# Hand-synchronised attention, layernorm and top-2 mixture-of-experts kernel with DRAM expert regions and software-pipelined engine loops

A Trainium2 kernel in raw Bass, reviewed for correctness before it was run.

## The reference

~~~python
import numpy as np
import jax
import jax.numpy as jnp
def _softmax(x, axis=-1):
    return jax.nn.softmax(x, axis=axis)
def _gelu(x):
    return jax.nn.gelu(x, approximate=True)
def _silu(x):
    return jax.nn.silu(x)
def _sigmoid(x):
    return jax.nn.sigmoid(x)
def _layernorm(x, axis=-1, eps=1e-05):
    m = jnp.mean(x, axis=axis, keepdims=True)
    v = jnp.var(x, axis=axis, keepdims=True)
    return (x - m) / jnp.sqrt(v + eps)
def _scatter_add(tgt, idx, src, axis=0):
    return tgt.at[idx].add(src)
def _segment_sum(src, seg, n):
    return jax.ops.segment_sum(src, seg, n)
kernel_name = 'mk_seq_postln_d1_jaxref_r8_9c6664'
def setup_inputs(seed: int=0):
    np.random.seed(seed)
    _w = jnp.asarray
    def _L0_attn_setup():
        import jax, jax.numpy as jnp
        import numpy as np
        DIM = 128
        key = jax.random.key(seed)
        kx, kw = jax.random.split(key)
        x = jax.random.normal(kx, (4, 256, DIM), dtype=jnp.float32)
        W_qkv = jax.random.normal(kw, (3 * DIM, DIM), dtype=jnp.float32) * DIM ** (-0.5)
        return {'x': x, 'W_qkv': W_qkv}
    _L0_attn_in = _L0_attn_setup()
    def _L0_ffn_setup():
        import jax, jax.numpy as jnp
        import numpy as np
        E, K, D, H = (8, 2, 128, 256)
        B, S = (1, 128)
        def _grouped_swiglu(x_sorted, counts, w1, w2, w3):
            if hasattr(jax.lax, 'ragged_dot'):
                gs = counts.astype(jnp.int32)
                h = jax.nn.silu(jax.lax.ragged_dot(x_sorted, w1, gs)) * jax.lax.ragged_dot(x_sorted, w3, gs)
                return jax.lax.ragged_dot(h, w2, gs)
            pos = jnp.arange(x_sorted.shape[0])
            eid = jnp.searchsorted(jnp.cumsum(counts), pos, side='right')
            out = jnp.zeros((x_sorted.shape[0], w2.shape[-1]), x_sorted.dtype)
            for e in range(w1.shape[0]):
                xm = jnp.where((eid == e)[:, None], x_sorted, 0.0)
                he = jax.nn.silu(xm @ w1[e]) * (xm @ w3[e])
                out = out + he @ w2[e]
            return out
        key = jax.random.key(seed)
        k0, k1, k2, k3, k4 = jax.random.split(key, 5)
        sD = 1.0 / np.sqrt(D)
        sH = 1.0 / np.sqrt(H)
        return {'hidden_states': jax.random.normal(k0, (B, S, D), jnp.float32), 'gate_w': jax.random.normal(k1, (E, D), jnp.float32) * sD, 'w1': jax.random.normal(k2, (E, D, H), jnp.float32) * sD, 'w2': jax.random.normal(k3, (E, H, D), jnp.float32) * sH, 'w3': jax.random.normal(k4, (E, D, H), jnp.float32) * sD}
    _L0_ffn_in = _L0_ffn_setup()
    _d = {'L0_attn_x': _L0_attn_in['x'], 'L0_attn_W_qkv': _L0_attn_in['W_qkv'], 'L0_ffn_gate_w': _L0_ffn_in['gate_w'], 'L0_ffn_w1': _L0_ffn_in['w1'], 'L0_ffn_w2': _L0_ffn_in['w2'], 'L0_ffn_w3': _L0_ffn_in['w3']}
    _x0 = _d['L0_attn_x']
    _d['L0_attn_x'] = jax.random.normal(jax.random.fold_in(jax.random.key(seed), 1), (32, 256, 128), dtype=_x0.dtype)
    del _x0
    return _d
def reference(L0_attn_x, L0_attn_W_qkv, L0_ffn_gate_w, L0_ffn_w1, L0_ffn_w2, L0_ffn_w3):
    def _L0_attn_ref(x, W_qkv):
        import jax, jax.numpy as jnp
        import numpy as np
        DIM = 128
        qkv = jnp.einsum('bnd,ed->bne', x, W_qkv)
        B, N, _ = qkv.shape
        qkv = qkv.reshape(B, N, 3, DIM).transpose(2, 0, 1, 3)
        q, k, v = (qkv[0], qkv[1], qkv[2])
        scale = DIM ** (-0.5)
        attn = jnp.einsum('bnd,bmd->bnm', q * scale, k)
        attn = jax.nn.softmax(attn, axis=-1)
        out = jnp.einsum('bnm,bmd->bnd', attn, v)
        return out
    def _L0_ffn_ref(hidden_states, gate_w, w1, w2, w3):
        import jax, jax.numpy as jnp
        import numpy as np
        E, K, D, H = (8, 2, 128, 256)
        B, S = (1, 128)
        def _grouped_swiglu(x_sorted, counts, w1, w2, w3):
            if hasattr(jax.lax, 'ragged_dot'):
                gs = counts.astype(jnp.int32)
                h = jax.nn.silu(jax.lax.ragged_dot(x_sorted, w1, gs)) * jax.lax.ragged_dot(x_sorted, w3, gs)
                return jax.lax.ragged_dot(h, w2, gs)
            pos = jnp.arange(x_sorted.shape[0])
            eid = jnp.searchsorted(jnp.cumsum(counts), pos, side='right')
            out = jnp.zeros((x_sorted.shape[0], w2.shape[-1]), x_sorted.dtype)
            for e in range(w1.shape[0]):
                xm = jnp.where((eid == e)[:, None], x_sorted, 0.0)
                he = jax.nn.silu(xm @ w1[e]) * (xm @ w3[e])
                out = out + he @ w2[e]
            return out
        x = hidden_states.reshape(-1, D)
        N = x.shape[0]
        scores = jax.nn.softmax(x @ gate_w.T, axis=-1)
        top_scores, sel = jax.lax.top_k(scores, K)
        sel_flat = sel.T.reshape(-1)
        scores_flat = top_scores.T.reshape(-1)
        order = jnp.argsort(sel_flat, stable=True)
        tok_sorted = order % N
        scores_sorted = scores_flat[order]
        counts = jnp.bincount(sel_flat, length=E)
        x_sorted = x[tok_sorted]
        y = _grouped_swiglu(x_sorted, counts, w1, w2, w3)
        weighted = y * scores_sorted[:, None]
        out = jnp.zeros((N, D), x.dtype).at[tok_sorted].add(weighted)
        return out.reshape(hidden_states.shape)
    x = L0_attn_x
    x = _layernorm(x + _L0_attn_ref(x, L0_attn_W_qkv), axis=-1)
    x = _layernorm(x + _L0_ffn_ref(x, L0_ffn_gate_w, L0_ffn_w1, L0_ffn_w2, L0_ffn_w3), axis=-1)
    return x
_drawn_inputs = setup_inputs
def setup_inputs(seed=0):
    import zlib
    import numpy as np
    out = dict(_drawn_inputs(seed))
    spreads = {}
    factors = {}
    for name, (base, spread) in spreads.items():
        noise = np.random.default_rng([zlib.crc32(name.encode()), seed]).standard_normal(out[name].shape)
        drawn = base * np.exp(spread * noise) if base else spread * noise
        out[name] = jnp.asarray(drawn.astype(out[name].dtype))
    for name, factor in factors.items():
        out[name] = (out[name] * factor).astype(out[name].dtype)
    return out
~~~

## The kernel

A first version; none has passed the check yet.

The kernel computes the whole post-layernorm block. It does attention with Wq and Wk folded into one matrix, then layernorm, top-2 routing over eight experts, SwiGLU experts, the weighted sum and a second layernorm. Tokens are scattered by rank into per-expert DRAM regions, padded to 128-row blocks and run as 136 blocks whose expert is read from a table at run time. Each engine runs its own software pipeline, with rolled loops of four steps per turn. Every hand-over between engines goes through counted semaphores.

~~~python
from contextlib import ExitStack
import concourse.bass as bass
from concourse import mybir
F32 = mybir.dt.float32
BF16 = mybir.dt.bfloat16
I32 = mybir.dt.int32
U32 = mybir.dt.uint32
ALU = mybir.AluOpType
ACT = mybir.ActivationFunctionType
X = mybir.AxisListType.X
P = 128
EPS = 1e-5
class At:
    def __init__(self, quarter, offset):
        self.quarter, self.offset = quarter, offset
    def __add__(self, n):
        return At(self.quarter, self.offset + n)
    def __sub__(self, n):
        return At(self.quarter, self.offset - n)
    @property
    def number(self):
        return self.quarter * 4 + self.offset
    @property
    def slot(self):
        return self.offset % 4
    @property
    def half(self):
        return self.offset % 2
    @property
    def turn(self):
        return self.quarter + self.offset // 4
    def valid(self, count):
        return not isinstance(self.quarter, int) or 0 <= self.number < count
def wait(engine, semaphore, value):
    if not isinstance(value, int) or value > 0:
        engine.wait_ge(semaphore, value)
def steps(engine, first_whole, last_whole, last, step):
    turns = (last_whole + 1 - first_whole) // 4
    for n in range(first_whole):
        step(At(0, n))
    with engine.Fori(0, turns) as turn:
        for n in range(4):
            step(At(turn, first_whole + n))
    for n in range(first_whole + 4 * turns, last + 1):
        step(At(0, n))
def attention_moe(nc, x, w_qkv, gate_w, w1, w2, w3, out):
    BATCHES, N, D = x.shape
    E, _, H = w1.shape
    C = N // P
    TILES = BATCHES * C
    TOKENS = BATCHES * N
    K = 2
    HC = H // P
    REGION = TOKENS + P
    DUMMY = E * REGION
    BLOCKS = -(-(TOKENS * K // P + E - 1) // 4) * 4
    ROW = D + 2
    SKIP = 2 * TOKENS
    SCALE = float(D) ** -0.5
    GROUP = 4
    GROUPS = TILES // GROUP
    assert D == P and N == 2 * P and H == 2 * P and BATCHES % 4 == 0
    x_tiles = x.rearrange("b (c p) d -> b p c d", p=P)
    out_groups = out.rearrange("b (c p) d -> p (b c) d", p=P)
    rows_dram = nc.dram_tensor("expert_rows", [DUMMY + P, ROW], F32, kind="Internal").ap()
    y_dram = nc.dram_tensor("expert_outputs", [2 * TOKENS, D], F32, kind="Internal").ap()
    y_groups = y_dram.rearrange("(t p k) d -> p t (k d)", p=P, k=K)
    with ExitStack() as ctx:
        def sb(name, shape, dt=F32):
            return ctx.enter_context(nc.sbuf_tensor(name, shape, dt))
        def sem(name):
            return ctx.enter_context(nc.semaphore(name))
        def sems(name, n):
            return [sem(f"{name}{i}") for i in range(n)]
        ident = sb("ident", [P, P])
        before = sb("before", [P, P], BF16)
        ones = sb("ones", [P, P], BF16)
        lane_i = sb("lane_i", [P, 8], I32)
        lane_f = sb("lane_f", [P, E])
        region_f = sb("region_f", [P, E])
        block_i = sb("block_i", [P, BLOCKS], I32)
        block_f = sb("block_f", [P, BLOCKS])
        token_i = sb("token_i", [P, TILES], I32)
        token_f = sb("token_f", [P, TILES])
        padding = sb("padding", [P, ROW])
        w_in = sb("w_in", [P, 3, D])
        wqk = sb("wqk", [P, D])
        wvT = sb("wvT", [P, D])
        gate_in = sb("gate_in", [E, D])
        gateT = sb("gateT", [P, E])
        w13 = sb("w13", [P, E, 2, H])
        w2s = sb("w2s", [P, E, HC, D])
        eps_col = sb("eps_col", [P, 1])
        xin = sb("xin", [P, 4, C, D])
        xT = sb("xT", [P, 2, N])
        yv = sb("yv", [P, 2, 2, N])
        nmax = sb("nmax", [P, 2, C])
        prob = sb("prob", [P, 2, C, N])
        psum_ = sb("psum_", [P, 2, C])
        rinv = sb("rinv", [P, 2, C])
        probT = sb("probT", [P, 2, C, N])
        hid = sb("hid", [P, 2, C, D])
        stats = sb("stats", [P, C, 6])
        mv = sb("mv", [P, 2, C, 2])
        lnv = sb("lnv", [P, C, 1])
        rstd = sb("rstd", [P, 2, C])
        x1 = sb("x1", [P, 4, C, ROW])
        x1T = sb("x1T", [P, 2, N])
        top = sb("top", [P, 2, C, 8])
        best = sb("best", [P, 2, C, 8], U32)
        onehot = sb("onehot", [P, 2, C, K, E])
        chosen = sb("chosen", [P, 2, C, E], BF16)
        seen = sb("seen", [P, 4, E], BF16)
        place = sb("place", [P, C, E])
        picked = sb("picked", [P, C, K, E])
        dest = sb("dest", [P, 4, C, K], U32)
        x1_all = sb("x1_all", [P, TILES, D])
        logit_all = sb("logit_all", [P, TILES, E])
        top_all = sb("top_all", [P, TILES, K])
        count = sb("count", [P, E])
        count_i = sb("count_i", [P, E], I32)
        nblk_i = sb("nblk_i", [P, E], I32)
        nblk = sb("nblk", [P, E])
        upto = sb("upto", [P, E])
        zero8 = sb("zero8", [P, E])
        skip_f = sb("skip_f", [P, E])
        tail_i = sb("tail_i", [P, E], I32)
        passed = sb("passed", [P, BLOCKS, E])
        passed_rows = sb("passed_rows", [P, BLOCKS, E])
        blk_e = sb("blk_e", [P, BLOCKS])
        blk_e7 = sb("blk_e7", [P, BLOCKS])
        blk_e_i = sb("blk_e_i", [P, BLOCKS], I32)
        blk_row = sb("blk_row", [P, BLOCKS])
        blk_row_i = sb("blk_row_i", [P, BLOCKS], I32)
        xb = sb("xb", [P, 4, ROW])
        xbT = sb("xbT", [P, 2, P])
        act1 = sb("act1", [P, 2, H])
        gated = sb("gated", [P, 2, H])
        gatedT = sb("gatedT", [P, 2, HC, P])
        yb = sb("yb", [P, 4, D])
        ydest = sb("ydest", [P, 4, 1], U32)
        shifted = sb("shifted", [P, TILES, E])
        expd = sb("expd", [P, TILES, E])
        total = sb("total", [P, TILES])
        score = sb("score", [P, TILES, K])
        yg = sb("yg", [P, 2, GROUP, K, D])
        sum0 = sb("sum0", [P, 2, GROUP, D])
        sum1 = sb("sum1", [P, 2, GROUP, D])
        stats2 = sb("stats2", [P, 2, GROUP, 6])
        mv2 = sb("mv2", [P, 2, GROUP, 2])
        lnv2 = sb("lnv2", [P, 2, GROUP])
        rstd2 = sb("rstd2", [P, 2, GROUP])
        res = sb("res", [P, 2, GROUP, D])
        bank = [ctx.enter_context(nc.psum_tensor(f"bank{i}", [P, 512], F32)) for i in range(8)]
        xT_ps = bank[0][:, 0:N]
        yv_ps = bank[1][:, :]
        s_ps = bank[2][:, :].rearrange("p (c n) -> p c n", c=C)
        pT_ps = [bank[3][:, 0:N], bank[7][:, 0:N]]
        o_ps = bank[4][:, 0:C * D].rearrange("p (c d) -> p c d", c=C)
        x1T_ps = bank[5][:, 0:N]
        logit_ps = bank[6][:, 0:C * E].rearrange("p (c e) -> p c e", c=C)
        rank_ps = bank[6][:, 64:64 + C * E].rearrange("p (c e) -> p c e", c=C)
        w_loaded = sem("w_loaded")
        e_loaded = sem("e_loaded")
        made = sem("made")
        made_v = sem("made_v")
        prep_ps = sem("prep_ps")
        prep_sb = sem("prep_sb")
        x_loaded = sems("x_loaded", 4)
        xT_ready = sem("xT_ready")
        xT_kept = sem("xT_kept")
        yv_ready = sem("yv_ready")
        yv_kept = sem("yv_kept")
        s_ready = sem("s_ready")
        nmax_ready = sem("nmax_ready")
        prob_ready = sem("prob_ready")
        pT_ready = sem("pT_ready")
        pT0_kept = sem("pT0_kept")
        pT1_kept = sem("pT1_kept")
        o_ready = sem("o_ready")
        hid_ready = sem("hid_ready")
        rinv_ready = sem("rinv_ready")
        stats_ready = sem("stats_ready")
        mv_ready = sem("mv_ready")
        lnv_ready = sem("lnv_ready")
        rstd_ready = sem("rstd_ready")
        x1_ready = sem("x1_ready")
        x1T_ready = sem("x1T_ready")
        x1T_kept = sem("x1T_kept")
        logit_ready = sem("logit_ready")
        top_ready = sem("top_ready")
        best_ready = sem("best_ready")
        onehot_ready = sem("onehot_ready")
        chosen_ready = sem("chosen_ready")
        seen_ready = sem("seen_ready")
        rank_ready = sem("rank_ready")
        place_ready = sem("place_ready")
        picked_ready = sem("picked_ready")
        dest_ready = sem("dest_ready")
        tagged = sem("tagged")
        pool_turns = sem("pool_turns")
        scattered = sems("scattered", 4)
        x1_copied = sems("x1_copied", 4)
        count_ready = sem("count_ready")
        table = sem("table")
        padded = sem("padded")
        xb_loaded = sems("xb_loaded", 4)
        xbT_ready = sem("xbT_ready")
        xbT_kept = sem("xbT_kept")
        h_ready = sem("h_ready")
        act_ready = sem("act_ready")
        gated_ready = sem("gated_ready")
        gT_ready = sem("gT_ready")
        gT_kept = sem("gT_kept")
        y_ready = sem("y_ready")
        y_kept = sem("y_kept")
        ydest_ready = sem("ydest_ready")
        y_scattered = sems("y_scattered", 4)
        score_steps = sem("score_steps")
        exp_ready = sem("exp_ready")
        yg_loaded = sems("yg_loaded", 2)
        sum0_ready = sem("sum0_ready")
        sum1_ready = sem("sum1_ready")
        stats2_ready = sem("stats2_ready")
        mv2_ready = sem("mv2_ready")
        lnv2_ready = sem("lnv2_ready")
        rstd2_ready = sem("rstd2_ready")
        res_ready = sem("res_ready")
        stored = sems("stored", 2)
        TABLE_DONE = 12
        WHOLE = (6, 29)
        LAST = BATCHES - 1 + 5
        WHOLE2 = (4, BLOCKS - 5)
        LAST2 = BLOCKS - 1 + 2
        block = ctx.enter_context(nc.Block())
        def store(sp, g):
            sp.wait_ge(res_ready, GROUP * (g + 1))
            sp.dma_start(out_groups[:, g * GROUP:(g + 1) * GROUP, :], res[:, g % 2]).then_inc(stored[g % 2], 16)
        @block.sync
        def _(sp):
            sp.dma_start(w_in[:], w_qkv.rearrange("(j e) d -> e j d", e=P)).then_inc(w_loaded, 16)
            sp.dma_start(gate_in[:], gate_w).then_inc(w_loaded, 16)
            def load(b):
                wait(sp, hid_ready, (b - 3).number)
                sp.dma_start(xin[:, b.slot], x_tiles[b.number]).then_inc(x_loaded[b.slot], 16)
            def keep(b):
                sp.wait_ge(x1_ready, (b + 1).number)
                sp.dma_start(x1_all[:, bass.ds(b.number * C, C), :], x1[:, b.slot, :, 0:D])\
                    .then_inc(x1_copied[b.slot], 16)
            def step(i):
                if (i + 2).valid(BATCHES):
                    load(i + 2)
                if (i - 2).valid(BATCHES):
                    keep(i - 2)
            load(At(0, 0))
            load(At(0, 1))
            for e in range(E):
                sp.dma_start(w13[:, e, 0, :], w1[e]).then_inc(e_loaded, 16)
                sp.dma_start(w13[:, e, 1, :], w3[e]).then_inc(e_loaded, 16)
                sp.dma_start(w2s[:, e], w2[e].rearrange("(c h) d -> h c d", h=P)).then_inc(e_loaded, 16)
            steps(sp, *WHOLE, LAST, step)
            sp.wait_ge(made_v, 9)
            sp.dma_start(rows_dram[DUMMY:DUMMY + P, :], padding[:]).then_inc(padded, 16)
            sp.wait_ge(table, TABLE_DONE)
            for s in range(4):
                sp.wait_ge(scattered[s], BATCHES // 4 * C * K * 16)
            for e in range(E):
                tail = sp.value_load(tail_i[0:1, e:e + 1], min_val=0, max_val=DUMMY - P)
                sp.dma_start(rows_dram[bass.ds(tail, P), :], padding[:]).then_inc(padded, 16)
            sp.wait_ge(padded, 16 * (E + 1))
            def load_block(j):
                row = sp.value_load(blk_row_i[0:1, bass.ds(j.number, 1)], min_val=0, max_val=DUMMY)
                wait(sp, xbT_ready, (j - 3).number)
                wait(sp, ydest_ready, (j - 3).number)
                sp.dma_start(xb[:, j.slot, :], rows_dram[bass.ds(row, P), :])\
                    .then_inc(xb_loaded[j.slot], 16)
            steps(sp, 4, BLOCKS - 1, BLOCKS - 1, load_block)
            for s in range(4):
                sp.wait_ge(y_scattered[s], BLOCKS // 4 * 16)
            for g in range(GROUPS):
                wait(sp, sum1_ready, GROUP * (g - 1))
                sp.dma_start(yg[:, g % 2].rearrange("p t k d -> p t (k d)"),
                             y_groups[:, g * GROUP:(g + 1) * GROUP, :]).then_inc(yg_loaded[g % 2], 16)
                if g >= 1:
                    store(sp, g - 1)
            store(sp, GROUPS - 1)
            for s in range(2):
                sp.wait_ge(stored[s], GROUPS // 2 * 16)
        @block.gpsimd
        def _(pool):
            pool.memset(ident[:], 0.0).then_inc(made, 1)
            pool.memset(before[:], 1.0).then_inc(made, 1)
            pool.memset(ones[:], 1.0).then_inc(made, 1)
            pool.wait_ge(made, 2)
            pool.affine_select(out=ident[:], in_=ident[:], compare_op=ALU.not_equal, fill=1.0,
                               base=0, pattern=[[-1, P]], channel_multiplier=1).then_inc(made, 1)
            pool.affine_select(out=before[:], in_=before[:], compare_op=ALU.is_gt, fill=0.0,
                               base=0, pattern=[[1, P]], channel_multiplier=-1).then_inc(made, 1)
            pool.iota(lane_i[:], [[1, 8]], 0, 0).then_inc(made, 1)
            pool.iota(block_i[:], [[1, BLOCKS]], 0, 0).then_inc(made, 1)
            pool.iota(token_i[:], [[2 * P, TILES]], 0, 2).then_inc(made, 1)
            def scatter(b):
                pool.wait_ge(dest_ready, (b + 1).number)
                pool.wait_ge(tagged, (b + 1).number)
                pool.sem_inc(pool_turns)
                for c in range(C):
                    for k in range(K):
                        pool.indirect_dma_start(
                            out=rows_dram, in_=x1[:, b.slot, c, :], in_offset=None,
                            out_offset=bass.IndirectOffsetOnAxis(ap=dest[:, b.slot, c, k:k + 1], axis=0)).then_inc(scattered[b.slot], 16)
            def step(i):
                if (i - 5).valid(BATCHES):
                    scatter(i - 5)
            steps(pool, *WHOLE, LAST, step)
            last_row = pool.alloc_register("last_row")
            pool.reg_mov(last_row, 2 * TOKENS - 1)
            def scatter_y(j):
                pool.wait_ge(y_kept, (j + 1).number)
                pool.wait_ge(ydest_ready, (j + 1).number)
                pool.sem_inc(pool_turns)
                pool.indirect_dma_start(
                    out=y_dram, in_=yb[:, j.slot, :], in_offset=None,
                    out_offset=bass.IndirectOffsetOnAxis(ap=ydest[:, j.slot, :], axis=0),
                    bounds_check=last_row, oob_is_err=False).then_inc(y_scattered[j.slot], 16)
            def step2(j):
                if (j - 2).valid(BLOCKS):
                    scatter_y(j - 2)
            steps(pool, *WHOLE2, LAST2, step2)
        @block.scalar
        def _(act):
            act.preload_act_table_set("natural_log_exp_and_others")
            act.wait_ge(prep_ps, 1)
            act.activation(wqk[:], bank[0][:, 0:D], ACT.Copy, scale=SCALE).then_inc(prep_sb, 1)
            act.wait_ge(prep_ps, 2)
            act.activation(wvT[:], bank[1][:, 0:D], ACT.Copy).then_inc(prep_sb, 1)
            act.wait_ge(prep_ps, 3)
            act.activation(gateT[:], bank[2][:, 0:E], ACT.Copy).then_inc(prep_sb, 1)
            def keep_xT(b):
                act.wait_ge(xT_ready, (b + 1).number)
                wait(act, s_ready, (b - 1).number)
                act.activation(xT[:, b.half], xT_ps, ACT.Copy).then_inc(xT_kept, 1)
            def keep_yv(b):
                act.wait_ge(yv_ready, (b + 1).number)
                wait(act, o_ready, (b - 1).number)
                act.activation(yv[:, b.half].rearrange("p j n -> p (j n)"), yv_ps, ACT.Copy)\
                    .then_inc(yv_kept, 1)
            def exponent(b):
                act.wait_ge(nmax_ready, (b + 1).number)
                wait(act, pT_ready, (b - 1).number)
                wait(act, rinv_ready, (b - 1).number)
                for c in range(C):
                    ins = act.activation(prob[:, b.half, c, :], s_ps[:, c, :], ACT.Exp,
                                         bias=nmax[:, b.half, c:c + 1],
                                         accum_out=psum_[:, b.half, c:c + 1])
                    ins.then_inc(prob_ready, 1)
            def keep_pT(b):
                act.wait_ge(pT_ready, (b + 1).number)
                wait(act, o_ready, (b - 1).number)
                act.activation(probT[:, b.half, 0, :], pT_ps[0], ACT.Copy).then_inc(pT0_kept, 1)
            def keep_x1T(b):
                act.wait_ge(x1T_ready, (b + 1).number)
                wait(act, logit_ready, (b - 1).number)
                act.activation(x1T[:, b.half], x1T_ps, ACT.Copy).then_inc(x1T_kept, 1)
            def deviation(b):
                act.wait_ge(mv_ready, (b + 1).number * C)
                act.activation(lnv[:], mv[:, b.half, :, 1:2], ACT.Ln, bias=eps_col[:, 0:1]).then_inc(lnv_ready, 1)
                act.wait_ge(lnv_ready, (b + 1).number)
                wait(act, x1_ready, (b - 1).number)
                act.activation(rstd[:, b.half, :], lnv[:, :, 0], ACT.Exp, scale=-0.5).then_inc(rstd_ready, 1)
            def tag(b):
                act.wait_ge(best_ready, (b + 1).number * C)
                act.activation(x1[:, b.slot, :, D + 1], best[:, b.half, :, 0], ACT.Copy)
                act.activation(x1[:, b.slot, :, D], token_f[:, bass.ds(b.number * C, C)], ACT.Copy)\
                    .then_inc(tagged, 1)
            def step(i):
                if (i - 1).valid(BATCHES):
                    exponent(i - 1)
                if i.valid(BATCHES):
                    keep_yv(i)
                if (i + 1).valid(BATCHES):
                    keep_xT(i + 1)
                if (i - 4).valid(BATCHES):
                    tag(i - 4)
                if (i - 3).valid(BATCHES):
                    keep_x1T(i - 3)
                if (i - 1).valid(BATCHES):
                    keep_pT(i - 1)
                if (i - 2).valid(BATCHES):
                    deviation(i - 2)
            act.wait_ge(made_v, 5)
            keep_xT(At(0, 0))
            steps(act, *WHOLE, LAST, step)
            act.wait_ge(score_steps, 1)
            act.activation(expd[:].rearrange("p t e -> p (t e)"), shifted[:].rearrange("p t e -> p (t e)"),
                           ACT.Exp).then_inc(exp_ready, 1)
            act.wait_ge(exp_ready, 1)
            act.wait_ge(score_steps, 2)
            act.activation(top_all[:, :, 1], top_all[:, :, 1], ACT.Exp).then_inc(exp_ready, 1)
            act.preload_act_table(ACT.Silu)
            def keep_xbT(j):
                act.wait_ge(xbT_ready, (j + 1).number)
                wait(act, h_ready, (j - 1).number)
                act.activation(xbT[:, j.half], bank[j.half][:, 0:P], ACT.Copy).then_inc(xbT_kept, 1)
            def silu(j):
                act.wait_ge(h_ready, (j + 1).number)
                wait(act, gated_ready, (j - 1).number)
                act.activation(act1[:, j.half], bank[2 + j.half][:, 0:H], ACT.Silu).then_inc(act_ready, 1)
            def keep_y(j):
                act.wait_ge(y_ready, (j + 1).number)
                wait(act, y_scattered[j.slot], j.turn * 16)
                act.activation(yb[:, j.slot], bank[6 + j.half][:, 0:D], ACT.Copy).then_inc(y_kept, 1)
            def step2(j):
                if j.valid(BLOCKS):
                    silu(j)
                if (j + 1).valid(BLOCKS):
                    keep_xbT(j + 1)
                if (j - 2).valid(BLOCKS):
                    keep_y(j - 2)
            keep_xbT(At(0, 0))
            steps(act, *WHOLE2, LAST2, step2)
            act.preload_act_table_set("natural_log_exp_and_others")
            for g in range(GROUPS):
                act.wait_ge(mv2_ready, GROUP * (g + 1))
                act.activation(lnv2[:, g % 2, :], mv2[:, g % 2, :, 1], ACT.Ln, bias=eps_col[:, 0:1]).then_inc(lnv2_ready, 1)
                act.wait_ge(lnv2_ready, g + 1)
                wait(act, res_ready, GROUP * (g - 1))
                act.activation(rstd2[:, g % 2, :], lnv2[:, g % 2, :], ACT.Exp, scale=-0.5).then_inc(rstd2_ready, 1)
        @block.tensor
        def _(pe):
            pe.wait_ge(w_loaded, 32)
            pe.wait_ge(made, 5)
            pe.matmul(bank[0][:, 0:D], w_in[:, 0, :], w_in[:, 1, :], start=True, stop=True).then_inc(prep_ps, 1)
            pe.transpose(bank[1][:, 0:D], w_in[:, 2, :], ident[:]).then_inc(prep_ps, 1)
            pe.transpose(bank[2][:, 0:E], gate_in[:, :], ident[0:E, 0:E]).then_inc(prep_ps, 1)
            pe.wait_ge(prep_sb, 3)
            def turn_x(b):
                pe.wait_ge(x_loaded[b.slot], 16 * (b.turn + 1))
                wait(pe, xT_kept, b.number)
                for c in range(C):
                    ins = pe.transpose(xT_ps[:, c * P:(c + 1) * P], xin[:, b.slot, c, :], ident[:])
                ins.then_inc(xT_ready, 1)
            def project(b):
                pe.wait_ge(xT_kept, (b + 1).number)
                wait(pe, yv_kept, b.number)
                pe.matmul(yv_ps[:, 0:N], wqk[:], xT[:, b.half, :], start=True, stop=True)
                for c in range(C):
                    ins = pe.matmul(yv_ps[:, N + c * D:N + (c + 1) * D], xT[:, b.half, c * P:(c + 1) * P],
                                    wvT[:], start=True, stop=True)
                ins.then_inc(yv_ready, 1)
            def weigh(b):
                pe.wait_ge(pT0_kept, (b + 1).number)
                pe.wait_ge(pT1_kept, (b + 1).number)
                wait(pe, hid_ready, b.number)
                for c in range(C):
                    for m in range(C):
                        ins = pe.matmul(o_ps[:, c, :], probT[:, b.half, m, c * P:(c + 1) * P],
                                        yv[:, b.half, 1, m * D:(m + 1) * D], start=(m == 0), stop=(m == C - 1))
                ins.then_inc(o_ready, 1)
            def turn_x1(b):
                pe.wait_ge(x1_ready, (b + 1).number)
                wait(pe, x1T_kept, b.number)
                for c in range(C):
                    ins = pe.transpose(x1T_ps[:, c * P:(c + 1) * P], x1[:, b.slot, c, 0:D], ident[:])
                ins.then_inc(x1T_ready, 1)
            def turn_prob(b):
                pe.wait_ge(prob_ready, (b + 1).number * C)
                wait(pe, pT0_kept, b.number)
                wait(pe, pT1_kept, b.number)
                for m in range(C):
                    for c in range(C):
                        ins = pe.transpose(pT_ps[m][:, c * P:(c + 1) * P],
                                           prob[:, b.half, c, m * P:(m + 1) * P], ident[:])
                ins.then_inc(pT_ready, 1)
            def score_(b):
                pe.wait_ge(yv_kept, (b + 1).number)
                wait(pe, prob_ready, b.number * C)
                for c in range(C):
                    ins = pe.matmul(s_ps[:, c, :], yv[:, b.half, 0, c * P:(c + 1) * P], xT[:, b.half, :],
                                    start=True, stop=True)
                ins.then_inc(s_ready, 1)
            def rank(b):
                pe.wait_ge(seen_ready, (b + 1).number * C)
                pe.matmul(rank_ps.rearrange("p c e -> p (c e)"), before[:],
                          chosen[:, b.half].rearrange("p c e -> p (c e)"), start=True, stop=False)
                at = 2 * b.half
                pe.matmul(rank_ps.rearrange("p c e -> p (c e)"), ones[:],
                          seen[:, at:at + C].rearrange("p c e -> p (c e)"), start=False, stop=True)\
                    .then_inc(rank_ready, 1)
            def route(b):
                pe.wait_ge(x1T_kept, (b + 1).number)
                for c in range(C):
                    ins = pe.matmul(logit_ps[:, c, :], x1T[:, b.half, c * P:(c + 1) * P], gateT[:],
                                    start=True, stop=True)
                ins.then_inc(logit_ready, 1)
            def step(i):
                if i.valid(BATCHES):
                    project(i)
                if (i + 1).valid(BATCHES):
                    turn_x(i + 1)
                if (i - 2).valid(BATCHES):
                    weigh(i - 2)
                if (i - 3).valid(BATCHES):
                    turn_x1(i - 3)
                if (i - 1).valid(BATCHES):
                    turn_prob(i - 1)
                if i.valid(BATCHES):
                    score_(i)
                if (i - 4).valid(BATCHES):
                    wait(pe, best_ready, (i - 3).number * C)
                    wait(pe, place_ready, (i - 4).number)
                    rank(i - 4)
                if (i - 3).valid(BATCHES):
                    route(i - 3)
            turn_x(At(0, 0))
            steps(pe, *WHOLE, LAST, step)
            pe.wait_ge(place_ready, BATCHES)
            pe.wait_ge(seen_ready, BATCHES * C)
            pe.matmul(bank[6][:, 0:E], ones[:], seen[:, 0, :], start=True, stop=True).then_inc(count_ready, 1)
            pe.wait_ge(e_loaded, 16 * 3 * E)
            pe.wait_ge(table, TABLE_DONE)
            def turn_block(j):
                pe.wait_ge(xb_loaded[j.slot], 16 * (j.turn + 1))
                wait(pe, xbT_kept, (j - 1).number)
                pe.transpose(bank[j.half][:, 0:P], xb[:, j.slot, 0:D], ident[:]).then_inc(xbT_ready, 1)
            def up(j):
                expert = pe.value_load(blk_e_i[0:1, bass.ds(j.number, 1)], min_val=0, max_val=E - 1)
                pe.wait_ge(xbT_kept, (j + 1).number)
                wait(pe, gated_ready, (j - 1).number)
                pe.matmul(bank[2 + j.half][:, :], xbT[:, j.half, :],
                          w13[:].rearrange("p e j h -> p (e j h)")[:, bass.ds(expert * (2 * H), 2 * H)],
                          start=True, stop=True).then_inc(h_ready, 1)
            def turn_gated(j):
                pe.wait_ge(gated_ready, (j + 1).number)
                wait(pe, gT_kept, (j - 1).number)
                for h in range(HC):
                    ins = pe.transpose(bank[4 + j.half][:, h * P:(h + 1) * P],
                                       gated[:, j.half, h * P:(h + 1) * P], ident[:])
                ins.then_inc(gT_ready, 1)
            def down(j):
                expert = pe.value_load(blk_e_i[0:1, bass.ds(j.number, 1)], min_val=0, max_val=E - 1)
                pe.wait_ge(gT_kept, (j + 1).number)
                wait(pe, y_kept, (j - 1).number)
                for h in range(HC):
                    ins = pe.matmul(bank[6 + j.half][:, 0:D], gatedT[:, j.half, h, :],
                                    w2s[:].rearrange("p e c d -> p (e c d)")[
                                        :, bass.ds(expert * (HC * D) + h * D, D)],
                                    start=(h == 0), stop=(h == HC - 1))
                ins.then_inc(y_ready, 1)
            def step2(j):
                if j.valid(BLOCKS):
                    up(j)
                if (j + 1).valid(BLOCKS):
                    turn_block(j + 1)
                if (j - 1).valid(BLOCKS):
                    turn_gated(j - 1)
                if (j - 2).valid(BLOCKS):
                    down(j - 2)
            turn_block(At(0, 0))
            steps(pe, *WHOLE2, LAST2, step2)
        @block.vector
        def _(ve):
            ve.memset(seen[:], 0.0).then_inc(made_v, 1)
            ve.memset(zero8[:], 0.0).then_inc(made_v, 1)
            ve.memset(eps_col[:], EPS).then_inc(made_v, 1)
            ve.wait_ge(made, 8)
            ve.tensor_copy(token_f[:], token_i[:]).then_inc(made_v, 1)
            ve.memset(padding[:], 0.0).then_inc(made_v, 1)
            ve.wait_ge(made_v, 5)
            ve.memset(padding[:, D:D + 1], float(SKIP)).then_inc(made_v, 1)
            ve.tensor_copy(block_f[:], block_i[:]).then_inc(made_v, 1)
            ve.tensor_copy(lane_f[:], lane_i[:]).then_inc(made_v, 1)
            ve.wait_ge(made_v, 8)
            ve.tensor_scalar(region_f[:], lane_f[:], float(REGION), None, ALU.mult).then_inc(made_v, 1)
            ve.wait_ge(made_v, 9)
            def row_max(b):
                ve.wait_ge(s_ready, (b + 1).number)
                wait(ve, prob_ready, (b - 1).number * C)
                ve.tensor_reduce(nmax[:, b.half, :], s_ps, X, ALU.max, negate=True).then_inc(nmax_ready, 1)
            def choose_a(b):
                ve.wait_ge(logit_ready, (b + 1).number)
                wait(ve, tagged, (b - 1).number)
                ve.tensor_scalar(logit_all[:, bass.ds(b.number * C, C), :], logit_ps, 1.0, None, ALU.mult)
                for c in range(C):
                    ve.max(top[:, b.half, c, :], logit_ps[:, c, :]).then_inc(top_ready, 1)
                ve.wait_ge(top_ready, (b + 1).number * C)
                ve.tensor_scalar(top_all[:, bass.ds(b.number * C, C), :], top[:, b.half, :, 0:K], 1.0, None,
                                 ALU.mult)
                for c in range(C):
                    ve.max_index(best[:, b.half, c, :], top[:, b.half, c, :], logit_ps[:, c, :])\
                        .then_inc(best_ready, 1)
            def choose_b(b):
                ve.wait_ge(best_ready, (b + 1).number * C)
                ve.tensor_tensor(onehot[:, b.half], lane_f[:, None, None, :].broadcast_to([P, C, K, E]),
                                 best[:, b.half, :, 0:K, None].broadcast_to([P, C, K, E]),
                                 ALU.is_equal).then_inc(onehot_ready, 1)
            def choose_c(b):
                ve.wait_ge(onehot_ready, (b + 1).number)
                wait(ve, rank_ready, (b - 1).number)
                ve.tensor_tensor(chosen[:, b.half], onehot[:, b.half, :, 0, :], onehot[:, b.half, :, 1, :],
                                 ALU.add).then_inc(chosen_ready, 1)
            def choose_d(b):
                ve.wait_ge(chosen_ready, (b + 1).number)
                at = 2 * b.half
                ve.tensor_tensor(seen[:, at + 1], seen[:, at], chosen[:, b.half, 0], ALU.add)\
                    .then_inc(seen_ready, 1)
                ve.wait_ge(seen_ready, b.number * C + 1)
                wait(ve, rank_ready, b.number)
                ve.tensor_tensor(seen[:, (at + 2) % 4], seen[:, at + 1], chosen[:, b.half, 1], ALU.add)\
                    .then_inc(seen_ready, 1)
            def place_a(b):
                ve.wait_ge(rank_ready, (b + 1).number)
                if (b + 1).valid(BATCHES):
                    ve.wait_ge(logit_ready, (b + 2).number)
                ve.tensor_tensor(place[:], rank_ps, region_f[:, None, :].broadcast_to([P, C, E]), ALU.add)\
                    .then_inc(place_ready, 1)
            def place_b(b):
                ve.wait_ge(place_ready, (b + 1).number)
                ve.tensor_tensor(picked[:], onehot[:, b.half],
                                 place[:, :, None, :].broadcast_to([P, C, K, E]), ALU.mult)\
                    .then_inc(picked_ready, 1)
            def place_c(b):
                ve.wait_ge(picked_ready, (b + 1).number)
                wait(ve, scattered[b.slot], b.turn * (C * K * 16))
                with nc.allow_low_precision(reason="row numbers, whole and below 2 ** 24"):
                    ve.tensor_reduce(dest[:, b.slot], picked[:], X, ALU.add).then_inc(dest_ready, 1)
            def residual(b):
                ve.wait_ge(prob_ready, (b + 1).number * C)
                ve.reciprocal(rinv[:, b.half], psum_[:, b.half]).then_inc(rinv_ready, 1)
                ve.wait_ge(rinv_ready, (b + 1).number)
                ve.wait_ge(o_ready, (b + 1).number)
                ve.wait_ge(x_loaded[b.slot], 16 * (b.turn + 1))
                for c in range(C):
                    ins = ve.scalar_tensor_tensor(out=hid[:, b.half, c, :], in0=o_ps[:, c, :],
                                                  scalar=rinv[:, b.half, c:c + 1],
                                                  in1=xin[:, b.slot, c, :], op0=ALU.mult, op1=ALU.add)
                ins.then_inc(hid_ready, 1)
            def statistics(b):
                ve.wait_ge(hid_ready, (b + 1).number)
                for c in range(C):
                    ve.bn_stats(stats[:, c, :], hid[:, b.half, c, :]).then_inc(stats_ready, 1)
            def aggregate(b):
                for c in range(C):
                    ve.bn_aggr(mv[:, b.half, c, :], stats[:, c, :]).then_inc(mv_ready, 1)
            def keep_pT(b):
                ve.wait_ge(pT_ready, (b + 1).number)
                wait(ve, o_ready, (b - 1).number)
                ve.tensor_copy(probT[:, b.half, 1, :], pT_ps[1]).then_inc(pT1_kept, 1)
            def normalise(b):
                ve.wait_ge(rstd_ready, (b + 1).number)
                ve.wait_ge(mv_ready, (b + 1).number * C)
                wait(ve, scattered[b.slot], b.turn * (C * K * 16))
                wait(ve, x1_copied[b.slot], b.turn * 16)
                for c in range(C):
                    ins = ve.tensor_scalar(x1[:, b.slot, c, 0:D], hid[:, b.half, c, :],
                                           mv[:, b.half, c, 0:1], rstd[:, b.half, c:c + 1],
                                           ALU.subtract, ALU.mult)
                ins.then_inc(x1_ready, 1)
            def step(i):
                if (i - 1).valid(BATCHES):
                    row_max(i - 1)
                if (i - 5).valid(BATCHES):
                    place_a(i - 5)
                if (i - 4).valid(BATCHES):
                    choose_a(i - 4)
                if (i - 5).valid(BATCHES):
                    place_b(i - 5)
                if (i - 4).valid(BATCHES):
                    choose_b(i - 4)
                if (i - 5).valid(BATCHES):
                    place_c(i - 5)
                if (i - 4).valid(BATCHES):
                    choose_c(i - 4)
                    choose_d(i - 4)
                if (i - 2).valid(BATCHES):
                    residual(i - 2)
                    statistics(i - 2)
                    ve.wait_ge(stats_ready, (i - 1).number * C)
                if (i - 1).valid(BATCHES):
                    keep_pT(i - 1)
                if (i - 2).valid(BATCHES):
                    aggregate(i - 2)
                    normalise(i - 2)
            steps(ve, *WHOLE, LAST, step)
            made_steps = [0]
            def tabled(ins):
                made_steps[0] += 1
                ins.then_inc(table, 1)
                ve.wait_ge(table, made_steps[0])
            ve.wait_ge(count_ready, 1)
            tabled(ve.tensor_copy(count[:], bank[6][:, 0:E]))
            tabled(ve.tensor_tensor(tail_i[:], count[:], region_f[:], ALU.add))
            tabled(ve.tensor_scalar(count_i[:], count[:], float(P - 1), None, ALU.add))
            tabled(ve.tensor_scalar(nblk_i[:], count_i[:], 7, None, ALU.logical_shift_right))
            tabled(ve.tensor_copy(nblk[:], nblk_i[:]))
            tabled(ve.tensor_tensor_scan(upto[:], nblk[:], zero8[:], 0.0, ALU.add, ALU.add))
            tabled(ve.tensor_scalar(skip_f[:], nblk[:], float(-P), float(REGION), ALU.mult, ALU.add))
            tabled(ve.tensor_tensor(passed[:], upto[:, None, :].broadcast_to([P, BLOCKS, E]),
                                    block_f[:, :, None].broadcast_to([P, BLOCKS, E]), ALU.is_le))
            ve.tensor_reduce(blk_e[:], passed[:], X, ALU.add)
            tabled(ve.tensor_tensor(passed_rows[:], passed[:], skip_f[:, None, :].broadcast_to([P, BLOCKS, E]),
                                    ALU.mult))
            tabled(ve.tensor_reduce(blk_row[:], passed_rows[:], X, ALU.add))
            tabled(ve.scalar_tensor_tensor(out=blk_row[:], in0=block_f[:], scalar=float(P), in1=blk_row[:],
                                           op0=ALU.mult, op1=ALU.add))
            ve.tensor_scalar(blk_e_i[:], blk_e[:], float(E - 1), None, ALU.min)
            ve.tensor_scalar(blk_row_i[:], blk_row[:], float(DUMMY), None, ALU.min).then_inc(table, 1)
            made_steps[0] += 1
            assert made_steps[0] == TABLE_DONE
            ve.tensor_tensor(shifted[:], logit_all[:], top_all[:, :, 0:1].broadcast_to([P, TILES, E]),
                             ALU.subtract).then_inc(score_steps, 1)
            ve.wait_ge(score_steps, 1)
            ve.tensor_tensor(top_all[:, :, 1], top_all[:, :, 1], top_all[:, :, 0], ALU.subtract)\
                .then_inc(score_steps, 1)
            ve.wait_ge(table, TABLE_DONE)
            def multiply(j):
                ve.wait_ge(act_ready, (j + 1).number)
                wait(ve, gT_ready, (j - 1).number)
                ve.tensor_tensor(gated[:, j.half], act1[:, j.half], bank[2 + j.half][:, H:2 * H], ALU.mult)\
                    .then_inc(gated_ready, 1)
            def keep_gT(j):
                ve.wait_ge(gT_ready, (j + 1).number)
                wait(ve, y_ready, (j - 1).number)
                ve.tensor_copy(gatedT[:, j.half].rearrange("p c t -> p (c t)"), bank[4 + j.half][:, 0:H])\
                    .then_inc(gT_kept, 1)
            def aim(j):
                ve.wait_ge(xb_loaded[j.slot], 16 * (j.turn + 1))
                wait(ve, y_scattered[j.slot], j.turn * 16)
                ve.scalar_tensor_tensor(out=ydest[:, j.slot, :], in0=xb[:, j.slot, D + 1:D + 2],
                                        scalar=blk_e[:, bass.ds(j.number, 1)], in1=xb[:, j.slot, D:D + 1],
                                        op0=ALU.not_equal, op1=ALU.add).then_inc(ydest_ready, 1)
            def step2(j):
                if (j - 1).valid(BLOCKS):
                    keep_gT(j - 1)
                if j.valid(BLOCKS):
                    aim(j)
                    multiply(j)
            steps(ve, *WHOLE2, LAST2, step2)
            ve.wait_ge(exp_ready, 2)
            ve.tensor_reduce(total[:], expd[:], X, ALU.add).then_inc(score_steps, 1)
            ve.wait_ge(score_steps, 3)
            ve.reciprocal(score[:, :, 0], total[:]).then_inc(score_steps, 1)
            ve.wait_ge(score_steps, 4)
            ve.tensor_tensor(score[:, :, 1], score[:, :, 0], top_all[:, :, 1], ALU.mult).then_inc(score_steps, 1)
            ve.wait_ge(score_steps, 5)
            for s in range(4):
                ve.wait_ge(x1_copied[s], BATCHES // 4 * 16)
            def combine(g):
                h = g % 2
                ve.wait_ge(yg_loaded[h], 16 * (g // 2 + 1))
                for t in range(GROUP):
                    tile = g * GROUP + t
                    ve.scalar_tensor_tensor(out=sum0[:, h, t, :], in0=yg[:, h, t, 0, :],
                                            scalar=score[:, tile, 0:1], in1=x1_all[:, tile, :],
                                            op0=ALU.mult, op1=ALU.add).then_inc(sum0_ready, 1)
                for t in range(GROUP):
                    tile = g * GROUP + t
                    ve.wait_ge(sum0_ready, tile + 1)
                    ve.scalar_tensor_tensor(out=sum1[:, h, t, :], in0=yg[:, h, t, 1, :],
                                            scalar=score[:, tile, 1:2], in1=sum0[:, h, t, :],
                                            op0=ALU.mult, op1=ALU.add).then_inc(sum1_ready, 1)
                for t in range(GROUP):
                    ve.wait_ge(sum1_ready, g * GROUP + t + 1)
                    ve.bn_stats(stats2[:, h, t, :], sum1[:, h, t, :]).then_inc(stats2_ready, 1)
                wait(ve, rstd2_ready, g - 1)
                for t in range(GROUP):
                    ve.wait_ge(stats2_ready, g * GROUP + t + 1)
                    ve.bn_aggr(mv2[:, h, t, :], stats2[:, h, t, :]).then_inc(mv2_ready, 1)
            def finish(g):
                h = g % 2
                ve.wait_ge(rstd2_ready, g + 1)
                wait(ve, stored[h], g // 2 * 16)
                for t in range(GROUP):
                    ve.tensor_scalar(res[:, h, t, :], sum1[:, h, t, :], mv2[:, h, t, 0:1], rstd2[:, h, t:t + 1],
                                     ALU.subtract, ALU.mult).then_inc(res_ready, 1)
            for g in range(GROUPS):
                combine(g)
                if g >= 1:
                    finish(g - 1)
            finish(GROUPS - 1)
_INS = ["L0_attn_x", "L0_attn_W_qkv", "L0_ffn_gate_w", "L0_ffn_w1", "L0_ffn_w2", "L0_ffn_w3"]
def kernel(**inputs):
    import numpy as _np
    import concourse.bacc as _bacc
    from concourse import mybir as _mybir
    from concourse.bass_utils import run_bass_kernel_spmd as _run
    nc = _bacc.Bacc("TRN2", target_bir_lowering=False, num_devices=1)
    arrays, args = {}, []
    for name in _INS:
        a = _np.ascontiguousarray(inputs[name])
        arrays[f"in_{name}_dram"] = a
        args.append(nc.dram_tensor(f"in_{name}_dram", a.shape, _mybir.dt.from_np(a.dtype), kind="ExternalInput").ap())
    shape = inputs["L0_attn_x"].shape
    args.append(nc.dram_tensor("out_0_dram", shape, _mybir.dt.float32, kind="ExternalOutput").ap())
    attention_moe(nc, *args)
    r = _run(nc, [arrays], core_ids=[0])
    return r.results[0]["out_0_dram"]
~~~

## The check

The check is the build for the chip, then a run in the instruction-level simulator with its race detector on. The run must end, and the outputs must be finite and agree with the reference within bounds. The ways it can end:

A. it passes
B. a data race: two accesses to the same memory (SBUF, PSUM or DRAM) that nothing orders, a PSUM bank conflict among them
C. a semaphore race: a wait that different increments can meet, or an increment or clear that is not ordered with a wait and can change what the wait sees
D. deadlock or hang: instructions wait on each other for ever, whether the build finds the cycle, the simulator stops, or the run times out
E. NaN or inf turns up in an output or on the way
F. wrong values: finite, but they differ from the reference by more than the check allows
G. a read of memory that was never written or still holds another tile's data, or an access out of bounds
H. the build refuses the kernel: no space, an operand or instruction that the hardware rules do not allow, or a check of the builder such as low-precision accumulation
I. the chip stops the program with an error

## The review, before the run

**Loop bounds.** `WHOLE = (6, 29)` gives six turns: steps 0–5 unrolled, 6–29 rolled, 30–36 unrolled. `WHOLE2` rolls 4–131 and unrolls up to 137. SP's `load_block` rolls 4–135. In rolled bodies every index is valid: `load(i + 2)` ends at 31 and `place_a` reaches at most b = 24. Slot, half and turn follow from the offset, also where `b.turn` is `quarter + 0` and the wait is for 0.

**PSUM banks.**
- Bank 6 is the delicate one, shared by `logit_ps`, `rank_ps` and the count.
- Before rank(i-4) and route(i-3), PE waits `best_ready` for i-4 and `place_ready` for i-5, so VE's earlier reads are done.
- VE's `place_a(b)` waits for rank(b) and also for `logit_ready` of b+1, so PE is not writing while it reads.
- The two rank matmuls are adjacent, so no other `start=True` clears the bits between them.
- Bank 2 (scores) is rewritten only after `prob_ready`. Banks 3 and 7 wait on both `pT0_kept` and `pT1_kept`. Bank 4 waits on `hid_ready`.
- In the expert phase, silu and multiply read one bank but are ordered by `act_ready`. `up(j)` waits for gated(j-2).

**Reused SBUF.**
- `xin`: load(b) waits for hid(b-4).
- `x1`: normalise(b) waits for `scattered` and `x1_copied` of b-4. tag(b) inherits that order through `best_ready`.
- `seen`: the four-deep ring is guarded by rank(b-2) and rank(b-1). The read of `seen[:, at]` is covered because `place_a(b-1)` waited for rank(b-1), which waited for `seen_ready`.
- `xb`: a reload waits for both `xbT_ready` and `ydest_ready`.
- `yb` and `ydest` wait on `y_scattered[slot]`.
- `yg`, `res`, `mv2` and `rstd2` are each released by the right group count.

**Same-engine dependences.** VE and ACT wait on their own semaphores before read-after-write (`rinv_ready`, `stats_ready`, `lnv_ready`, `tabled`). `blk_e` has no increment, but several later VE waits cover it.

**Semaphore totals.**
- `scattered`: 8·4·16 = 512.
- `y_scattered`: 34·16 = 544.
- `padded`: 16·9.
- `table`: 12.
- `made`: 8; `made_v`: 9.
- DMA waits on a shared semaphore always ask for the full total outstanding.

**Deadlock.** Each step's waits point to an earlier step or an earlier operation of the same step. Examples are weigh(i-2) before keep_yv(i), and row_max, then exponent, then turn_prob(i-1). The store and load order in the final phase also closes.

**Indices and coverage.** REGION is 8320, so the largest tail is 7·8320+8192 = DUMMY−128. Block counts sum to at most 135, within 136. Surplus blocks clamp to DUMMY, whose rows are written. Tail padding covers the partial block, so no unwritten DRAM is read. Padding rows carry 16384, above `last_row` = 16383, and are dropped. Every real token writes both of its y rows.

**Numerics.** `seen` never exceeds 64, so it is exact in bf16. Row numbers stay below 2^24. Scores are 1/total and exp(top1−top0)/total without renormalising, as in the reference. A near-tie flip in top-2 is unlikely in fp32.

**Space.** SBUF is about 150 KiB per partition. All eight PSUM banks are used.

**Least trust.** The indirect scatters deserve the least trust. `out=rows_dram` is hit by four DMAs per batch with nothing ordering them, and the padding write to DUMMY rows is issued while scatters may still be in flight. The actual rows are disjoint, so this is a race only if an indirect write counts as the whole tensor. Next come builder limits: many register-held wait values per loop body, a dynamic `blk_e` scalar operand, `bounds_check` as a register, and a U32 input to ACT.

Chances: A 53%, B 15%, C 4%, D 4%, E 1%, F 7%, G 3%, H 12%, I 1%.

Forecast: A.

## The result

The version passed the check.

## Why

The check passed, so no run shows a fault. What follows comes from reading the code, and every slip named is not run.

**Bank 6.** Logits sit in columns 0–15 and ranks in columns 64–79, on all partitions. PE runs `rank(b)` and then `route(b + 1)` in one step. A wait for `rank_ready` alone would therefore let VE read ranks while PE writes the next logits into the same bank. `place_a` closes this with `ve.wait_ge(logit_ready, (b + 2).number)`. In the other direction PE waits on `best_ready` and `place_ready` before `rank(i - 4)`. Without the extra logit wait, two engines could be in one bank at once, although their columns differ. The two rank matmuls are adjacent, so no other `start=True` comes between them.

**Expert regions.** A scattered row is `e * REGION` plus its rank, and the rank is below 8192. The last 128 rows of each 8320-row region are spare, so a tail of 128 padding rows never reaches the next region. Before any block load, SP waits for 8·4·16 = 512 on each `scattered[s]` and then for `sp.wait_ge(padded, 16 * (E + 1))`. The early padding write to `DUMMY` may overlap the scatters in time but never in rows, because its rows start at `E * REGION`. With the `padded` wait missing, a partly filled block could read rows not yet written.

**Block count.** The sum of the rounded-up counts is at most 135 and `BLOCKS` is 136. Surplus blocks clamp to `DUMMY`, whose rows are padding. With 128 blocks, some tokens could get no output row, and the final `yg` loads would read unwritten DRAM.

**Output rows.** `ydest` is twice the token number, plus one when the block's expert is not the token's first choice. Each token therefore writes both of its rows. A padding row's `ydest` is 16384 or 16385 against a last row of 16383, and the scatter is issued with `oob_is_err=False`.

**Final loop.** For each g, SP issues the load of group g before `store(sp, g - 1)`. VE runs `combine(g)` before `finish(g - 1)`, and `combine(g)` needs that load. With store before load, SP would wait on `res_ready` for group g-1 while VE waited on the load that SP had not issued.

**Reused slots.** `x1` is rewritten only after `scattered[b.slot]` and `x1_copied[b.slot]` reach the totals of the previous use. `xb` waits for both of its readers, PE through `xbT_ready` and VE through `ydest_ready`. Dropping the second wait would let a reload overwrite the tag columns that `aim` reads.

**Numerics.** `seen` holds at most 64 per partition, which is exact in bf16. Row numbers stay below 2^24.

The evidence does not say which waits are necessary and which are spare. The wait on `rank_ready` inside `choose_d`, for instance, is already covered by `place_a` of the batch before. Nothing waits on `pool_turns`, and nothing shown tells whether the build needs it. The pass covers only the routing that the tested inputs produced. Heavily skewed expert counts rest on the arithmetic above.

## On a chip

The Trainium skill's page "ScalarE: Activation LUTs" measures `exp` on the chip off by up to 165 ULP for inputs in [1, 2). The attention probabilities, which feed routing, pass through `exp`, so whether a near-tie between the second and third expert falls the same way on a chip is open. Nothing shown times the kernel or runs its Pool-issued scatters on hardware.

## The review in hindsight

The forecast was right. Two steps stand out. The first was the walk through bank 6, which found that `place_a` waits for the next batch's logits as well as for the rank. The second was the region arithmetic: largest tail at `DUMMY` − 128, at most 135 blocks, padding rows beyond `last_row`.

The place it trusted least, the scatters and the early padding write to `DUMMY`, was judged correctly: the rows are disjoint, and the race detector did not object. The builder worries it listed (register-held waits, the U32 input to ACT, `bounds_check` as a register) were left open, and the pass settles them for the build and the simulator.

There are small gaps. The deadlock paragraph states a rule for all steps but works only a few hand-overs. It says the store and load order in the final phase closes without showing that the opposite order on SP would hang. The shapes add up to roughly 140 KiB of SBUF rather than 150, which changes nothing. `pool_turns`, incremented and never waited on, goes unmentioned.

## What to carry to other kernels

When two results share a PSUM bank, check each reader against every writer of that bank and against the other engines' readers: the Trainium skill's PSUM page reports collisions between engines even at disjoint columns and between two reads, so a wait for the reader's own producer may not be enough. Where data is scattered into fixed regions by run-time counts, work out the largest row, the largest tail and the largest block count, and find the wait that puts every write before the first read. In a hand-synchronised pipeline, write down each engine's order of operations within one step and test each wait against it.
